# A change to a kernel

A Trainium2 kernel in Tile. Each change is traced through the code before it is run; then its result is given, and at the end why.

## The reference

~~~python
import numpy as np
import jax
import jax.numpy as jnp
def _softmax(x, axis=-1):
    return jax.nn.softmax(x, axis=axis)
def _gelu(x):
    return jax.nn.gelu(x, approximate=True)
def _silu(x):
    return jax.nn.silu(x)
def _sigmoid(x):
    return jax.nn.sigmoid(x)
def _layernorm(x, axis=-1, eps=1e-5):
    m = jnp.mean(x, axis=axis, keepdims=True)
    v = jnp.var(x, axis=axis, keepdims=True)
    return (x - m) / jnp.sqrt(v + eps)
def _scatter_add(tgt, idx, src, axis=0):
    return tgt.at[idx].add(src)
def _segment_sum(src, seg, n):
    return jax.ops.segment_sum(src, seg, n)
kernel_name = 'mk_adj_resnorm_d2_adj_512_050c91'
def setup_inputs(seed: int = 0):
    np.random.seed(seed)
    _w = jnp.asarray
    def _rec_inputs():
        import jax
        import jax.numpy as jnp
        _gk = jax.random.key(seed)
        x = -0.0002928 + 1 * jax.random.normal(jax.random.fold_in(_gk, 1), (3327, 512), jnp.float32)
        _a = jax.random.bernoulli(jax.random.fold_in(_gk, 2), 0.00961827, (3327, 3327))
        _af = _a.astype(jnp.float32)
        adj = _af
        return x, adj
    x, adj = _rec_inputs()
    def _L0_gnn_setup():
        import jax, jax.numpy as jnp
        import numpy as np
        N = 8192
        D = 512
        L = 2
        NEG_SLOPE = 0.01
        def _gat_layer(x, W, adj):
            proj = x @ W
            Wh, Ws = jnp.split(proj, 2, axis=-1)
            scores = Wh @ Ws.T
            a = jax.nn.softmax(scores, axis=-1) * adj
            out = a @ Wh
            out = out + x
            return jax.nn.leaky_relu(out, NEG_SLOPE)
        key = jax.random.key(seed)
        k1, k2, k3 = jax.random.split(key, 3)
        inputs = jax.random.normal(k1, (N, D), dtype=jnp.float32)
        adj = jax.random.randint(k2, (N, N), 0, 2).astype(jnp.float32)
        W_stack = jax.random.normal(k3, (L, D, 2 * D), dtype=jnp.float32) * (1.0 / np.sqrt(D))
        return {'inputs': inputs, 'adj': adj, 'W_stack': W_stack}
    _L0_gnn_all = _L0_gnn_setup()
    _L0_gnn_in = {k: v for k, v in _L0_gnn_all.items() if k in ('W_stack', )}
    del _L0_gnn_all
    def _L1_gnn_setup():
        import jax, jax.numpy as jnp
        import numpy as np
        def _bin_sign(v):
            return jnp.sign(v)
        def _bin_sign_z(v):
            return jnp.maximum(jnp.sign(v), 0.0)
        key = jax.random.key(seed)
        k1, k2, k3 = jax.random.split(key, 3)
        N, D_IN, D_OUT = (8192, 512, 512)
        x = jax.random.normal(k1, (N, D_IN), dtype=jnp.float32)
        support = jax.random.uniform(k2, (N, N), dtype=jnp.float32)
        weight = jax.random.normal(k3, (D_OUT, D_IN), dtype=jnp.float32)
        return {'x': x, 'support': support, 'weight': weight}
    _L1_gnn_all = _L1_gnn_setup()
    _L1_gnn_in = {k: v for k, v in _L1_gnn_all.items() if k in ('weight', )}
    del _L1_gnn_all
    return {
        "x": x,
        "adj": adj,
        "L0_gnn_W_stack": _L0_gnn_in["W_stack"],
        "L1_gnn_weight": _L1_gnn_in["weight"],
    }
def reference(x, adj, L0_gnn_W_stack, L1_gnn_weight):
    import jax
    import jax.numpy as jnp
    def _L0_gnn_ref(inputs, adj, W_stack):
        import jax, jax.numpy as jnp
        import numpy as np
        N = 8192
        D = 512
        L = 2
        NEG_SLOPE = 0.01
        def _gat_layer(x, W, adj):
            proj = x @ W
            Wh, Ws = jnp.split(proj, 2, axis=-1)
            scores = Wh @ Ws.T
            a = jax.nn.softmax(scores, axis=-1) * adj
            out = a @ Wh
            out = out + x
            return jax.nn.leaky_relu(out, NEG_SLOPE)
        x = inputs
        for l in range(W_stack.shape[0]):
            x = _gat_layer(x, W_stack[l], adj)
        return x
    def _L1_gnn_ref(x, support, weight):
        import jax, jax.numpy as jnp
        import numpy as np
        def _bin_sign(v):
            return jnp.sign(v)
        def _bin_sign_z(v):
            return jnp.maximum(jnp.sign(v), 0.0)
        bw = _bin_sign(weight)
        ba = _bin_sign_z(x)
        xw = ba @ bw.T
        out = support @ xw
        return jax.nn.relu(out)
    x = _layernorm(x + _L0_gnn_ref(x, adj, L0_gnn_W_stack), axis=-1)
    x = _layernorm(x + _L1_gnn_ref(x, adj, L1_gnn_weight), axis=-1)
    return x
_drawn_inputs = setup_inputs
def setup_inputs(seed=0):
    import zlib
    import numpy as np
    out = dict(_drawn_inputs(seed))
    spreads = {}
    factors = {}
    for name, (base, spread) in spreads.items():
        noise = np.random.default_rng([zlib.crc32(name.encode()), seed]).standard_normal(out[name].shape)
        drawn = base * np.exp(spread * noise) if base else spread * noise
        out[name] = jnp.asarray(drawn.astype(out[name].dtype))
    for name, factor in factors.items():
        out[name] = (out[name] * factor).astype(out[name].dtype)
    return out
~~~

## The kernel

This version passes the check below. Parts that the changes do not touch are left out, as marked.

~~~python
from contextlib import ExitStack
import concourse.bass as bass
import concourse.tile as tile
from concourse import mybir
from concourse.bass import ts
from concourse.masks import make_identity
from concourse._compat import with_exitstack
F32 = mybir.dt.float32
F16 = mybir.dt.float16
F8 = mybir.dt.float8e4
BF16 = mybir.dt.bfloat16
I32 = mybir.dt.int32
# ... lines 13 to 16 left out
P = 128
# ... lines 18 to 20 left out
HW = CW // 2
# ... lines 22 to 27 left out
QUADS = ((1, 2, 3, 4, 5), (1, 2, 3, 4, 5))
# ... lines 29 to 47 left out
):
    nc = tc.nc
    N, D = x.shape
    L = w_stack.shape[0]
# ... lines 52 to 55 left out
    NQ = NT // 2
# ... lines 57 to 69 left out
    keep = ctx.enter_context(tc.tile_pool(name="keep", bufs=1))
    ring = ctx.enter_context(tc.tile_pool(name="ring", bufs=2))
    ops = ctx.enter_context(tc.tile_pool(name="ops", bufs=2))
    small = ctx.enter_context(tc.tile_pool(name="small", bufs=4))
    ps_ch = ctx.enter_context(tc.tile_pool(name="ps_ch", bufs=3, space=PSUM))
    ps_acc = ctx.enter_context(tc.tile_pool(name="ps_acc", bufs=4, space=PSUM))
    ps_tr = ctx.enter_context(tc.tile_pool(name="ps_tr", bufs=1, space=PSUM))
    LOOK = 2 * NQ + 5
    SBUFS = LOOK + 4
    def slot(shape, dtype, name):
        return ring.tile(shape, dtype, tag="s", bufs=SBUFS, name=name)
# ... lines 81 to 101 left out
    deg = keep.tile([P, NQ, HW], F8, name="deg")
    nc.vector.memset(deg.rearrange("p g i -> p (g i)").bitcast(F32), 0.0)
    dull = keep.tile([P, 2 * HW], F8, name="dull")
# ... lines 105 to 112 left out
    adj_d = tc.dram_tile([NQ, P, NQ, 2, HW], F8, name="adj_d")
# ... lines 114 to 120 left out
    def load_rows(eng, dst, src, r):
        cut = r - r % 16
        engines = eng if isinstance(eng, tuple) else (eng,)
# ... lines 124 to 127 left out
    def load_laid(eng, dst, src, n):
        full = n // B
        cut = (n - full * B) // 16 * 16
        for a in range(P // B):
            if full:
                eng.dma_start(
# ... lines 134 to 136 left out
            for lo, hi in ((0, cut), (cut, n - full * B)):
                if lo < hi:
                    eng.dma_start(
# ... lines 140 to 150 left out
    def seven(lane, name, multiply, c11, c12, c21, c22):
        pool, tag = lane
        bank, held = {}, {}
# ... lines 154 to 157 left out
        def copied(i, b):
            if not held:
                two = slot([P, 2, HW], F32, f"h_{name}")
                held.update(zip(("p5", "u2"), (two[:, 0], two[:, 1])))
            nc.scalar.copy(held[i], bank[b])
# ... lines 163 to 167 left out
        return [
# ... lines 169 to 171 left out
            lambda: (product(3, "Y", False), add(c12, bank["Y"], held["u2"])),
            lambda: (product(7, "Z", False), add(c22, bank["Z"], held["p5"])),
# ... lines 174 to 178 left out
    def sums_by(eng, *of):
        return [
            lambda to=to, a=a, b=b, op=op: eng.tensor_tensor(to, a, b, op) for to, a, b, op in of
        ]
    def left_sums(a11, a12, a21, a22, s1, s2, s3, s4, eng=nc.vector):
        return sums_by(
            eng, (s1, a21, a22, ALU.add), (s2, s1, a11, ALU.subtract),
            (s3, a11, a21, ALU.subtract), (s4, a12, s2, ALU.subtract),
# ... lines 187 to 194 left out
        for w, _ in todo:
# ... lines 196 to 205 left out
        at = [
            ((i + 0.5) / len(part), n, do) if callable(do) else (do[0], n, do[1])
            for n, part in enumerate(lists) for i, do in enumerate(part)
        ]
        for _, _, do in sorted(at, key=lambda e: e[:2]):
# ... lines 211 to 229 left out
    def quad_sums(l, i, pair0, pair1):
# ... lines 231 to 234 left out
        held = [slot([P, 4, P], F32, f"xh{e}_{l}_{i}") for e in range(2)]
        at = {n: held[n // 4][:, n % 4] for n in range(6)}
# ... lines 237 to 240 left out
        def sub(to, a, b, eng=nc.gpsimd):
            eng.tensor_tensor(to, a, b, ALU.subtract)
        def add(to, a, b, eng=nc.gpsimd):
            eng.tensor_tensor(to, a, b, ALU.add)
# ... lines 245 to 317 left out
    def sums_w(l):
        wsum_of[l] = ops.tile([P, 4, 2, HD], F32, tag="gb", bufs=1, name=f"wsum_{l}")
# ... lines 320 to 340 left out
    def project(l, pre):
# ... lines 342 to 356 left out
        def transpose_first(lane, pair):
            pool, tag = lane
            if pair == 0:
                xTs[0] = pre.tile([P, KD, CW], F32, tag="xT", bufs=2, name=f"xT_{l}_0")
# ... lines 361 to 369 left out
        def transpose_x_begin(c):
            xTs[c] = pre.tile([P, KD, CW], F32, tag="xT", bufs=2, name=f"xT_{l}_{c}")
# ... lines 372 to 379 left out
        wa = pre.tile([P, KD, D], F32, tag="wa", bufs=1, name=f"wa_{l}")
# ... lines 381 to 395 left out
        m = pre.tile([P, KD, D], F32, tag="m", bufs=1, name=f"m_{l}")
        if l == 0:
            m_of[l] = [m[:, 0:2], m[:, 2:4]]
        msum = pre.tile([P, 4, 2, HD], F32, tag="msum", bufs=1, name=f"msum_{l}")
# ... lines 400 to 404 left out
        def keys(c, a, of):
# ... lines 406 to 409 left out
            def store():
                to = xs_d[l][q]
                eng = nc.sync if q // 2 in QUADS[l] else nc.gpsimd
                for raw in (A11, A12, A22):
                    eng.dma_start(out=to[:, raw], in_=of[raw])
                eng.dma_start(out=to[:, S1 : S2 + 1], in_=of["s12"])
                eng.dma_start(out=to[:, S4 : S3 + 1], in_=of["s34"])
# ... lines 417 to 494 left out
        def sums_m():
            of = left(*m_of[l])
            run(left_sums(
                *(of[i] for i in (A11, A12, A21, A22, S1, S2, S3, S4)),
                eng=nc.gpsimd if l else nc.vector,
# ... lines 500 to 565 left out
    def attention(l, att):
# ... lines 567 to 574 left out
        ga = ops.tile([P, 7, 2, HW], F32, tag="ga", bufs=1, name=f"ga_{l}")
        gb = ops.tile([P, 5, 2, HW], F32, tag="gb", bufs=1, name=f"gb_{l}")
# ... lines 577 to 588 left out
        def query_sums(c):
            def sub(r, a, b, eng=nc.vector):
                eng.tensor_tensor(extra(c, r), a, b, ALU.subtract)
# ... lines 592 to 629 left out
        def quad_scores(c, i):
            mine = halves_of(c)
            w = len(mine) * P
            for q in (2 * i, 2 * i + 1):
                for g in mine:
                    sc[g, q] = slot([P, 2, HW], F32, f"s_{l}_{g}_{q}")
            lo, hi = mine[0], mine[-1]
# ... lines 637 to 642 left out
            def fresh(n):
                at[n] = att.tile([P, w], F32, tag=n, bufs=1, name=f"q{n}_{l}_{c}_{i}")
# ... lines 645 to 673 left out
            for r, b, name in (
                (11, "P", "c10"), (8, "Q", "c21"), (23, "P", "c11"), (14, "Q", "c31"),
                (22, "Q", "u2"), (1, "P", "c30"), (25, "Q", "u3"), (20, "R", "c01"),
                (4, "P", "c20"), (13, "R", "c00"),
            ):
                got.append((place[r] + 0.03, lambda b=b, name=name: keep_as(b, name)))
            for r, b, name, other in (
                (16, "R", "c10", "c10"), (12, "P", "c31", "c31"), (9, "R", "c11", "c11"),
                (21, "Q", "c10", "c10"), (7, "P", "c00", "c00"), (24, "S", "u3", "u3"),
                (6, "P", "c01", "c01"), (5, "Q", "c01", "c01"), (15, "S", "c20", "c20"),
                (18, "P", "c21", "c21"), (2, "Q", "c11", "c11"), (10, "T", "c21", "c21"),
                (17, "V", "c30", "c30"), (0, "T", "c31", "c31"),
            ):
                got.append((
                    place[r] + 0.082, lambda name=name, b=b, other=other: out(name, b, other)
                ))
            got += [
                (place[21] + 0.09, lambda: seed("Q", "u2")),
                (place[6] + 0.09, lambda: more("c30")),
                (4.2, lambda: more("c00")),
            ]
            tops = [(g, q) for q in (2 * i, 2 * i + 1) for g in mine]
            for n, (g, q) in enumerate(tops):
                place_ = ((4.79, 5.49, 5.79, 6.49) if i < NQ // 2 - 1 else (4.35, 4.79, 5.35, 5.79))[n]
                got.append((place_, lambda g=g, q=q: maximum(g, q)))
            for at_, do in got:
                k = int(at_ // 1)
                early.setdefault(v + k, []).append((at_ - k, do))
        def maximum(i, q):
            t = sc[i, q]
            if q == NQ - 1 and pad:
                nc.vector.tensor_scalar(
                    t[:, 1], t[:, 1], there[:, 0:1], there[:, 1:2], ALU.mult, ALU.add
                )
            if q == 1:
                top[i] = att.tile([P, 2, HW], F32, tag=f"top{i % 2}", bufs=1,
                                  name=f"top_{l}_{i}")
                nc.vector.tensor_tensor(top[i], sc[i, 0], t, ALU.max)
            elif q > 1:
                nc.vector.tensor_tensor(top[i], top[i], t, ALU.max)
        def scores(c, q, s):
            if dense(c) and q // 2 in quads:
                if (q % 2, s) == (0, 0):
                    quad_scores(c, q // 2)
                return []
            mine = halves_of(c)
            if s == 0:
                for i in mine:
                    sc[i, q] = slot([P, 2, HW], F32, f"s_{l}_{i}_{q}")
            w = len(mine) * P
            lo, hi = sc[mine[0], q][:, :, :w], sc[mine[-1], q][:, :, HW - w :]
            c11, c21, c12, c22 = lo[:, 0], lo[:, 1], hi[:, 0], hi[:, 1]
            def copied(name, bank):
                ch[name] = att.tile([P, w], F32, tag=name, bufs=1, name=f"{name}_{l}_{c}_{q}")
                nc.scalar.copy(ch[name], ch[bank])
            def z1():
                product(c, q, "Z", A11, B11, True)
                ch["X"] = ps_ch.tile([P, w], F32, tag="ch", name=f"pX_{l}_{c}_{q}")
                nc.scalar.copy(ch["X"], ch["Z"])
            def y5():
                product(c, q, "Y", S1, T1, True)
                copied("p5", "Y")
            def z6():
                product(c, q, "Z", S2, T2, False)
                copied("u2", "Z")
            def y3():
                product(c, q, "Y", S4, B22, False)
            def add12():
                nc.vector.tensor_tensor(c12, ch["Y"], ch["u2"], ALU.add)
            def z7():
                product(c, q, "Z", S3, T3, False)
            def add22():
                nc.vector.tensor_tensor(c22, ch["Z"], ch["p5"], ALU.add)
            def x2():
                product(c, q, "X", A12, B21, False)
                nc.scalar.copy(c11, ch["X"])
            def z4():
                product(c, q, "Z", A22, T4, False)
                nc.scalar.copy(c21, ch["Z"])
            if s == 1:
# ... lines 754 to 760 stand in the diff
                    for i, plan in zip(mine, plans):
                        for (n, at), do in zip(plan, column_max(i)):
                            early.setdefault(v + n, []).append((at, do))
            if s == 0:
                return [(0.06, z1), (0.31, y5), (0.56, z6), (0.81, y3), (0.94, add12)]
            return [
                (0.02, z7), (0.15, add22), (0.35, x2), (0.68, z4),
            ] + [(0.62, lambda i=i: maximum(i, q)) for i in mine[1:]]
        def column_max(g):
            w = HW // B
            part = small.tile([P, w], F32, tag="mxq", bufs=1, name=f"mxq_{l}_{g}")
            quad = small.tile([P, P // B, w], F32, tag="mx4", bufs=1, name=f"mx4_{l}_{g}")
            whole = small.tile([P, w], F32, tag="mx", bufs=1, name=f"mx_{l}_{g}")
            t = top[g]
            folded, turned = t[:, 0], t[:, 1]
            copy = nc.vector.tensor_copy if g < 1 else nc.scalar.copy
            def offsets():
                off[g] = att.tile([P, HW], F32, tag="off", bufs=1, name=f"off_{l}_{g}")
                return off[g]
            def fold():
                nonlocal folded
                if g % 2:
                    folded = att.tile([P, HW], F32, tag="fold", bufs=1, name=f"fold_{l}_{g}")
                nc.vector.tensor_tensor(folded, t[:, 0], t[:, 1], ALU.max)
            def turn():
                nonlocal turned
                if g % 2:
                    turned = offsets()
                nc.vector.transpose(turned, folded)
                nc.vector.reduce_max(
                    part, turned.rearrange("p (r u) -> p r u", u=B), axis=AX.X
                )
            def across():
                for a in range(P // B):
                    copy(quad[:B, a], part[ts(a, B)])
                nc.vector.reduce_max(
                    whole[:B], quad[:B].rearrange("p a r -> p r a"), axis=AX.X
                )
            def along():
                for a in range(1, P // B):
                    copy(whole[ts(a, B)], whole[:B])
            def back():
                to = off[g] if g % 2 else offsets()
                nc.vector.transpose(
                    to.rearrange("p (r u) -> p r u", u=B),
                    whole.unsqueeze(2).to_broadcast([P, w, B]),
                )
                if half_cols(g)[1] < HW:
                    nc.vector.memset(to[:, half_cols(g)[1] :], -FAR)
            return fold, turn, across, along, back
        def load_adj(g, q):
            i0, n = half_cols(g)
            at = att.tile([P, 2, HW], F32, tag="adj", bufs=4, name=f"adj_{l}_{g}_{q}")
            adj[g, q] = at
            def some(j, m, w=HW):
                k = j * N + i0
                if k + m * N <= N * N:
                    return adjT.rearrange("j i -> (j i)")[k : k + m * N].rearrange(
                        "(j i) -> j i", i=N
                    )[:, :w]
                return adjT[j : j + m, i0 : i0 + w]
            j1, j2 = 2 * q * P, (2 * q + 1) * P
            r = rows(2 * q + 1)
            if r == P:
                nc.sync.dma_start(
                    out=at, in_=some(j1, 2 * P).rearrange("(a p) i -> p a i", p=P)
                )
                return
            nc.sync.dma_start(out=at[:, 0], in_=some(j1, P))
            cut = r - r % 16
            nc.sync.dma_start(out=at[:cut, 1], in_=some(j2, cut))
            nc.sync.dma_start(out=at[cut : r - 1, 1], in_=some(j2 + cut, r - 1 - cut))
            nc.sync.dma_start(out=at[r - 1 : r, 1, :n], in_=some(j2 + r - 1, 1, n))
            if n < HW:
                nc.sync.dma_start(out=at[r - 1 : r, 1, n:], in_=some(j2 + r - 2, 1)[:, n:])
            nc.sync.dma_start(out=at[r:, 1], in_=some(j2, P - r))
        def spread(g):
            nc.scalar.copy(beside[l][:, 0], off[g])
        def shift(g, q):
            s = sc[g, q]
            at = beside[l][:, 0:1]
            nc.vector.tensor_tensor(s, s, at.to_broadcast([P, 2, HW]), ALU.subtract)
        def exponential(g, q):
            if q == 0:
                total[g] = att.tile([P, 2, HW], F32, tag="total", name=f"total_{l}_{g}")
                nc.scalar.activation(total[g], sc[g, q], AF.Exp)
            nc.scalar.activation(sc[g, q], sc[g, q], AF.Exp)
        def running(g, q):
            if q > 0:
                nc.vector.tensor_tensor(total[g], total[g], sc[g, q], ALU.add)
        def masked(g, q):
            s = sc[g, q]
            nc.vector.tensor_tensor(s, s, adj[g, q], ALU.mult)
# ... lines 854 to 860 stand in the diff
            for a in range(2):
                nc.gpsimd.tensor_tensor(deg[:, g], deg[:, g], adj[g, q][:, a], ALU.add, saturate=False)
        def keep_blocks(g, q):
            nc.gpsimd.dma_start(out=adj_d[g][:, q], in_=adj.pop((g, q, "b")))
        def exact(g, q):
            at = adj.pop((g, q))
            i = g * NQ + q
            at = at.rearrange("p a i -> p (a i)")
            nc.vector.scalar_tensor_tensor(
                dull, at, 0.0, at, ALU.is_gt, ALU.not_equal, accum_out=cnt[:, i : i + 1],
                saturate=False,
            )
        def sums(g, q, s):
            t = att.tile([P, 3, P], F32, tag="as", bufs=3, name=f"as_{l}_{g}_{q}")
            a11, a21, a12, a22 = s[:, 0, :P], s[:, 0, P:], s[:, 1, :P], s[:, 1, P:]
            s2, s3, s4 = (t[:, i] for i in range(3))
            nc.gpsimd.tensor_tensor(s3, a11, a21, ALU.subtract)
            nc.gpsimd.tensor_tensor(a21, a21, a22, ALU.add)
            nc.gpsimd.tensor_tensor(s2, a21, a11, ALU.subtract)
            nc.gpsimd.tensor_tensor(s4, a12, s2, ALU.subtract)
            asum[g, q] = a11, a12, s2, s3, a21, s4, a22
        def load_ws(g, q):
            t = att.tile([P, 4, HD], F32, tag="ws", bufs=WS, name=f"ws_{l}_{g}_{q}")
            nc.sync.dma_start(out=t, in_=ws_d[l][q])
            ws[g, q] = t
        def values(g, q):
            sc.pop((g, q))
            a = asum.pop((g, q))
            t = ws.pop((g, q))
            w = wh[q]
            b = w[:, 0], w[:, 1], t[:, 1], t[:, 2], t[:, 0], w[:, 2], t[:, 3]
            if q == 0:
                acc[g] = [
                    ps_acc.tile([P, 2, HD], F32, tag="acc", name=f"acc_{l}_{g}_{i}")
                    for i in range(4)
                ]
            def one(i):
                nc.tensor.matmul(
                    acc[g][i // 2][:, i % 2], a[i], b[i],
                    start=(q == 0 and i % 2 == 0), stop=(q == NQ - 1), skip_group_check=True,
                )
            got = [((i + 0.5) / 7, lambda i=i: one(i)) for i in range(7)]
            if q == NQ - 1:
                got += [
                    (at, lambda i=i: take_out(g, i))
                    for i, at in ((1, 0.34), (3, 0.59), (5, 0.91), (6, 1.06))
                ]
            return got
        def take_out(g, i):
            def s(name):
                out_[name] = att.tile([P, HD], F32, tag=f"o{name}", bufs=1,
                                      name=f"o{name}_{l}_{g}")
                return out_[name]
            if i == 1:
                out_[g] = [
                    ring.tile([P, D], F32, tag="h", name=f"h_{l}_{t}") for t in half_tiles(g)
                ]
            lo, hi = (out_.get(g) or (None, None))
            if i == 1:
                nc.scalar.copy(s("p1"), acc[g][0][:, 0])
                nc.vector.tensor_tensor(lo[:, :HD], acc[g][0][:, 1], out_["p1"], ALU.add)
            elif i == 3:
                nc.vector.tensor_tensor(s("u2"), acc[g][1][:, 0], out_["p1"], ALU.add)
                nc.vector.tensor_tensor(s("u3"), acc[g][1][:, 1], out_["u2"], ALU.add)
            elif i == 5:
                c12 = lo[:, HD:]
                nc.vector.tensor_tensor(c12, acc[g][2][:, 0], out_["u2"], ALU.add)
                nc.vector.tensor_tensor(hi[:, HD:], acc[g][2][:, 0], out_["u3"], ALU.add)
                nc.vector.tensor_tensor(c12, acc[g][2][:, 1], c12, ALU.add)
            elif i == 6:
                nc.vector.tensor_tensor(hi[:, :HD], acc[g][3][:, 0], out_["u3"], ALU.add)
        def finish(g):
            sm = total[g][:, 0]
            nc.gpsimd.tensor_tensor(sm, sm, total[g][:, 1], ALU.add)
            pz = beside[l][:, 1].rearrange("p (i r) -> p i r", i=2)
            rz = small.tile([P, 2], F32, tag="rz", name=f"rz_{l}_{g}")
            hs = out_.pop(g)
            mine = half_tiles(g)
            held = {}
            def norm():
                for i in range(2):
                    nc.tensor.transpose(pz[:, i], sm[:, ts(i, P)], ident)
                nc.vector.reduce_sum(rz, pz, axis=AX.X)
                nc.vector.reciprocal(rz, rz)
            def fetch(i):
                t = mine[i]
                span = slice(t * P, t * P + rows(t))
                for name, src in (("xres", x1_d), ("x0", x)) if last else (("xres", x),):
                    xr = ring.tile([P, D], F32, tag="xr", name=f"{name}_{l}_{t}")
                    load_rows(nc.sync, xr, src[span, :], rows(t))
                    held[i, name] = xr
            def scaled(i):
                r = rows(mine[i])
                nc.vector.scalar_tensor_tensor(
                    hs[i][:r], hs[i][:r], rz[:r, i : i + 1], held[i, "xres"][:r],
                    ALU.mult, ALU.add,
                )
            def leaky(i):
                hh = hs[i]
                r = rows(mine[i])
                nc.vector.scalar_tensor_tensor(
                    hh[:r], hh[:r], NEG_SLOPE, hh[:r], ALU.mult, ALU.max
                )
            def stored(i):
                t, hh = mine[i], hs[i]
# ... lines 966 to 972 stand in the diff
                    scaled(i)
                leaky(i)
                stored(i)
            def statistics(i):
                t, hh = mine[i], hs[i]
                r = rows(t)
                st = small.tile([P, 6], F32, tag="bn", name=f"bn_{t}")
                nc.vector.bn_stats(st[:r], hh[:r])
                nc.vector.bn_aggr(mv[:r, t, :], st[:r])
            def signs(i):
                t, hh = mine[i], hs[i]
                r = rows(t)
                top_ = att.tile([P, HD], F16, tag="op1", bufs=1, name=f"ba_{t}")
                nc.vector.tensor_scalar(
                    top_[:r], hh[:r, HD:], mv[:r, t, 0:1], FIELD, ALU.is_gt, ALU.mult
                )
                if g < SOON:
                    to = att.tile([P, HD], F16, tag="ou2", bufs=1, name=f"pk_{t}")
                else:
                    to = packed(t)
                nc.vector.scalar_tensor_tensor(
                    to[:r], hh[:r, :HD], mv[:r, t, 0:1], top_[:r], ALU.is_gt, ALU.add
                )
                if g < SOON:
                    nc.gpsimd.dma_start(out=pk_d[:, t], in_=to)
            def sign(i):
                statistics(i)
                signs(i)
            fetch(0)
            wait = [lambda: None] if g == NQ - 2 else []
            if not last:
                fetch(1)
                return wait + [
                    norm, lambda: scaled(0), lambda: residual(0), lambda: scaled(1),
                    lambda: residual(1),
                ]
            if g < NQ - 3:
                return [
                    norm, lambda: scaled(0), lambda: leaky(0),
                    lambda: (stored(0), fetch(1)), lambda: statistics(0), lambda: signs(0),
                    lambda: scaled(1), lambda: leaky(1), lambda: stored(1),
                    lambda: statistics(1), lambda: signs(1),
                ]
            return wait + [
                norm, lambda: residual(0), lambda: sign(0), lambda: fetch(1), lambda: None,
                lambda: residual(1), lambda: sign(1),
            ] if g < NQ - 1 else [
                norm, lambda: residual(0), lambda: (sign(0), fetch(1)),
                lambda: residual(1), lambda: sign(1),
            ]
        if last:
            wts = {}
            def load_weight(k):
                wts[k] = ring.tile([P, D], F32, tag="h", name=f"wT_{k}")
                nc.sync.dma_start(out=wts[k], in_=weightT[ts(k, P), :])
            for k in range(KD):
                early[4 * k - 24] = [(0.9, lambda k=k: load_weight(k))]
                early[4 * k - 22] = [(0.7, lambda k=k: binary_weight(k, wts.pop(k)))]
            for n, do in enumerate(checks):
                early.setdefault(NQ * SOON + 2 + n, []).append((0.66, do))
            n0, n1 = len(ahead) - LOOK + 1, len(steps)
            some = part(0, 0, SOON) + part(0, SOON, EARLY)
            for n, e in enumerate(some):
                at = n * (n1 - n0) / len(some)
                early.setdefault(n0 + int(at), []).append(
                    (0.15 + 0.75 * (at - int(at)), lambda e=e: aggregate(*e))
                )
            early.setdefault(n1 - 2, []).append((0.9, lambda: constants(0, NT - 2)))
            for n in range(3):
                early.setdefault(n1 - 4 + n, []).append((0.95, lambda n=n: load_h(n)))
        else:
            end = len(ahead) - LOOK
            parts = []
            for i in range(2 * KD):
                h, t = divmod(i, KD)
                early[end - 22 + 2 * i] = [(0.9, lambda h=h, t=t: load_w_laid(l + 1, h, t))]
                early.setdefault(end - 6 + i, []).append(
                    (0.75, lambda h=h, t=t: turn_w(l + 1, h, t))
                )
            def begin_m():
                m_of[l + 1] = [
                    ops.tile([P, 2, D], F32, tag="xs", name=f"m{e}_{l + 1}") for e in range(2)
                ]
            early[end + 3] = [(0.9, lambda: load_w(l + 1, 0))]
            n = len(steps) - end - 3
            early[end + 2] = [(0.2, begin_m)]
            for i, do in enumerate(product_m(l + 1, ch_lane)):
                early.setdefault(end + 3 + i * n // (KD * KD), []).append(
                    (0.3 + 0.4 * (i % 2), do)
                )
            early.setdefault(end + 7, []).append((0.6, lambda: parts.extend(sums_w(l + 1))))
            def turn_first(a):
                if a == 0:
                    x_first[l + 1] = ops.tile(
                        [P, KD, CW], F32, tag="ga", bufs=1, name=f"xT_{l + 1}_0"
                    )
                turn_x(x_first[l + 1], a, laid.pop(0))
            def load_first(a):
                laid.append(slot([P, P // B, P], F32, f"xr_{l + 1}_{a}"))
                load_laid(nc.sync, laid[-1], x1_d[ts(a, P), :], P)
            def keys_of_first(a):
                of, todo = key_sums(l + 1, a, a, x_first[l + 1])
                run(todo)
                keys_first[l + 1, a] = of, []
            laid, n = [], len(steps)
            for a in range(CT):
                early.setdefault(n - 9 + a, []).append((0.9, lambda a=a: load_first(a)))
                early.setdefault(n - 4 + a // 2, []).append((0.45, lambda a=a: turn_first(a)))
            for a in range(CT // 2):
                early.setdefault(n - 2, []).append((0.6 + a / 10, lambda a=a: keys_of_first(a)))
            for i in range(4):
                early.setdefault(end + 7 + i, []).append((0.65, lambda: parts.pop(0)()))
        first = NQ * (NQ - 3) - 4
        mine = [i for i, e in enumerate(steps) if e[1] % L == l]
        late = [i for i in mine if i >= first][::-1]
        alone = list(range(11 - LOOK, -2, 2))
        room = [i for i, e in enumerate(steps[:first]) if e[1] % L != l and 3 <= e[1] < 10]
        places = alone + [
            room[n * len(room) // (len(late) - len(alone))] for n in range(len(late) - len(alone))
        ]
        blocks = {i: steps[i] for i in mine if i < first}
        blocks.update({i: steps[j] for i, j in zip(places, late)})
        later, after = [], []
        for v in range(-LOOK - 4, len(steps)):
            u = v + LOOK
            if 0 <= v + WS - 1 < len(steps):
                load_ws(*steps[v + WS - 1])
            if 0 <= v + 4 < len(steps):
                load_adj(*steps[v + 4])
            if v + 4 in blocks and (v + 4 < 0 or blocks[v + 4] != steps[v + 4]):
                load_adj(*blocks[v + 4])
            if 0 <= u + 2 < len(ahead):
                c, q, h = ahead[u + 2]
                if h == 0:
                    load_xs(c, q)
            if u == -4:
                load_gs(0, 0, 7)
            c, i = divmod(u, 2 * NQ)
            if 0 <= c < NC - 1 and 22 <= i < 25:
                load_gs(c + 1, 2 * i - 44, 1 if i == 24 else 2)
            if dense(c) and i == 0 and quads:
                for n, at, do in query_sums(c):
                    early.setdefault(v + n, []).append((at, do))
            work, after = after, []
            if 0 <= c < NC - 1 and i == 2 * NQ - 1:
                work += [
                    (at, lambda c=c, n=n: load_gs(c + 1, n)) for n, at in ((5, 0.43), (6, 0.8))
                ]
            if 0 <= v + 3 < len(steps):
# ... lines 1122 to 1134 stand in the diff
                    (0.6, lambda: narrow(*of)), (0.61, lambda: degrees(*of)),
                    (0.66, lambda: exact(*of)),
                ]
                after.append((0.5, lambda of=of: keep_blocks(*of)))
            if later and (last or v + 2 not in blocks or len(later) > 5 - v % NQ // 2):
                work += [(0.8, later.pop(0))]
            if 0 <= u < len(ahead):
                work += scores(*ahead[u])
            if v >= 0:
                work += values(*steps[v])
            work += early.get(v, [])
            for _, do in sorted(work, key=lambda e: e[0]):
                do()
            if v >= 0 and steps[v][1] == NQ - 1:
                later += finish(steps[v][0])
            if last:
                load_products(v)
        if not last:
            for do in later:
                do()
            return
        some = part(1, 0, EARLY) + part(2, 0, EARLY)
        for n, do in enumerate(later):
            do()
            for e in some[20 * n : 20 * n + 20]:
                aggregate(*e)
        finale(att)
    JL = 4
    NS = -(-NQ // JL)
    SOON = NQ - 3
    EARLY = NQ - 1
    pk, ah, po, whole = {}, {}, {}, {}
    def packed(t):
        return pk[t // 4][:, t % 4]
    def load_products(v):
        n = v - NQ * SOON - NQ
        if n == -1:
            for j in (5, 6):
                pk[j] = slot([P, 4, HD], F16, f"pk_{j}")
            if rows(NT - 1) < P:
                nc.gpsimd.memset(packed(NT - 1), 0.0)
        if 0 <= n < SOON:
            if n % 2 == 0:
                pk[n // 2] = pk.get(n // 2) or slot([P, 4, HD], F16, f"pk_{n // 2}")
            a = n % 2 * 2
            nc.sync.dma_start(
                out=pk[n // 2][:, a : a + 2], in_=pk_d[:, 2 * n : 2 * n + 2]
            )
        n = v - NQ * (NQ - 2) - 5
        if 0 <= n < NS:
            load_aggregate(0, n)
        n = v - NQ * NQ + 3 * NS
        if 0 <= n < 3 * NS:
            load_aggregate(1 + n // NS, n % NS)
    def part(g, lo, hi):
        if g == NQ - 1:
            return [(g, p, a, e) for e in range(2) for p in range(lo, hi) for a in range(2)]
        return [(g, p, a, e) for p in range(lo, hi) for a in range(2) for e in range(2)]
    def load_aggregate(g, s):
        n = min(JL, NQ - s * JL)
        t = slot([P, JL, 2, HW], F8, f"ahl_{g}_{s}")
        nc.sync.dma_start(out=t[:, :n], in_=adj_d[g][:, s * JL : s * JL + n])
        for p in range(n):
            ah[g, s * JL + p] = t[:, p]
    def aggregate(g, p, a, e):
        if (p, a, e) == (0, 0, 0):
            pool, tag = tr_lane if g % 4 == 3 else ch_lane
            if g == NQ - 1:
                po[g] = [pool.tile([P, HW], F32, tag=tag, name=f"agg_{g}_{k}") for k in range(2)]
            else:
                whole[g] = pool.tile([P, 2, HW], F32, tag=tag, name=f"agg_{g}")
                po[g] = [whole[g][:, 0], whole[g][:, 1]]
        begin = (p, a) == (0, 0) and (e == 0 or g == NQ - 1)
        nc.tensor.matmul(
            po[g][e], packed(2 * p + a)[:, ts(e, P)], ah[g, p][:, a],
            start=begin, stop=(p, a) == (NQ - 1, 1), skip_group_check=True,
        )
    r_of, h_of, pw, out_of, late = {}, {}, {}, {}, {}
    def constants(lo, hi):
        if lo == 0:
            late["nmr"] = small.tile([P, NT], F32, tag="nmr", bufs=1, name="nmr")
            late["near"] = small.tile([P, 1], F32, tag="near", bufs=1, name="near")
# ... lines 1217 to 1232 left out
    def checks_of():
        def exact_all():
            late["bad"] = small.tile([P, 2], F32, tag="bad", bufs=1, name="bad")
# ... lines 1236 to 1249 left out
        def across():
            flag = small.tile([1, 1], F32, tag="flag", bufs=1, name="flag")
            late["flag"] = small.tile([1, 1], I32, tag="flag_i", bufs=1, name="flag_i")
# ... lines 1253 to 1258 left out
    def finale(att):
# ... lines 1260 to 1328 left out
        work = [(3.6, lambda: cut(2)), (3.72, lambda: part_two(2))]
        for g in range(3, NQ):
            todo = part(g, 0, NQ)
            work += [
# ... lines 1333 to 1335 left out
            if g + 1 < NQ:
                work += [
                    (g + s / NS, lambda g=g, s=s: load_aggregate(g + 1, s)) for s in range(NS)
                ]
            if g < g0:
                work += [(g + 1.0, lambda g=g: cut(g)), (g + 1.06, lambda g=g: part_two(g))]
        for t in range(NT):
            at = first + gap * t
            at = {NT - 6: NQ - 1.46, NT - 4: NQ - 0.52, NT - 3: NQ - 0.38}.get(t, at)
            if t % 2 == 0 and t >= 6:
                work.append((at - 2.0, lambda t=t: load_h(t // 2)))
            if t >= 4:
                work.append((min(at - 1.0, g0), lambda t=t: standard(t)))
            if t < NT - 2:
                work += [
# ... lines 1351 to 1355 left out
        work += [
# ... lines 1357 to 1360 left out
        work.append((g0 - 1.4, lambda: flagged.append(
            nc.values_load(late["flag"][0:1, 0:1], min_val=0, max_val=2 * CW)
        )))
        for _, do in sorted(work, key=lambda e: e[0]):
# ... lines 1365 to 1377 left out
        with cmp.Else():
            for t in range(NT):
# ... lines 1380 to 1408 left out
                h = h_of[t] = att.tile([P, D], F32, tag="adj", bufs=4, name=f"hf_{t}")
# ... lines 1410 to 1414 left out
    for l in range(L):
        with tc.tile_pool(name=f"pre{l}", bufs=1, reuse_waits="tile") as pre:
            with tc.manual_schedule():
                project(l, pre)
        with tc.tile_pool(name=f"att{l}", bufs=2, reuse_waits="tile") as att:
# ... lines 1420 to 1447 left out
~~~

## The check

Each version is built for the chip and then run in the instruction-level simulator with its race detector on. The run must end, and the outputs must be finite and agree with the reference within bounds. A version can fail by a data race, a semaphore race, a deadlock, NaN or inf, wrong values, a read of memory that it has not written, or a refusal by the build. The simulator fills memory that was never written with NaN and refuses most reads of bytes that still belong to an earlier tile. Tile gives a tile its slot at its first write; tiles of one tag take their slots in the order in which the code first writes them, while other ready work may be reordered; a deadlock over slots is found when the kernel is built. The race detector takes semaphore waits and drains, with what follows from them, as order. Queue order serves between TensorE's matmuls and transposes, except in the row-tile case below; on another engine it does not order a compute instruction's write after an earlier compute instruction's read, whatever the distance. It also counts as data races, when nothing orders them, two engines on one PSUM bank and 32-partition quadrant, reads included; two matmuls from different row tiles of one tiling mode into one bank and quadrant; and two Pool instructions in which different Q7 cores both read or both write the same 16 partitions, the cores being counted from each operand's start partition. A wait on an engine's compute instruction covers its earlier compute instructions. Most reads of SBUF or PSUM bytes last written under another tensor's name are refused, padding included.

## Change 1, to the kernel above

~~~diff
--- before.py
+++ after.py
@@ -754,7 +754,7 @@
                 after.append((-0.05, lambda: maximum(mine[0], q)))
                 if q == NQ - 1:
                     plans = [
-                        ((1, -0.04), (1, 0.2), (1, 0.6), (2, 0.16), (2, 0.17)) if mine[0] == 0
+                        ((1, -0.04), (1, 0.2), (1, 0.97), (2, 0.16), (2, 0.17)) if mine[0] == 0
                         else ((1, -0.04), (1, 0.2), (1, 0.7), (2, 0.02), (2, 0.3)),
                         ((2, 0.68), (5, 0.83), (6, 0.83), (7, 0.83), (8, 0.83)),
                     ]
@@ -854,7 +854,7 @@
             sums(g, q, s)
         def narrow(g, q):
             t = adj[g, q, "b"] = att.tile(
-                [P, 2, HW], F8, tag="adj_b", bufs=2, name=f"ab_{l}_{g}_{q}"
+                [P, 2, HW], F8, tag="adj_b", bufs=3, name=f"ab_{l}_{g}_{q}"
             )
             nc.scalar.copy(t, adj[g, q], saturate=False)
         def degrees(g, q):
@@ -966,7 +966,8 @@
                 r = rows(t)
                 span = slice(t * P, t * P + r)
                 if last:
-                    nc.vector.tensor_tensor(hh[:r], hh[:r], held[i, "x0"][:r], ALU.add)
+                    eng = nc.gpsimd if g < NQ - 3 else nc.vector
+                    eng.tensor_tensor(hh[:r], hh[:r], held[i, "x0"][:r], ALU.add)
                 load_rows(nc.gpsimd, h_d[span, :] if last else x1_d[span, :], hh, r)
             def residual(i):
                 if last:
@@ -1122,13 +1123,12 @@
                 s3 = steps[v + 3]
                 if not any(s3):
                     work.append((-0.02, lambda: spread(0)))
-                at = 0.12 if v >= 0 else 0.33 if v < -2 else 0.45
-                work += [(0.0, lambda: shift(*s3)), (at, lambda: exponential(*s3))]
+                work += [(0.25, lambda: shift(*s3)), (0.75, lambda: exponential(*s3))]
                 if s3[1] == NQ - 1 and s3[0] + 1 < NQ:
                     work.append((0.9, lambda: spread(s3[0] + 1)))
             if 0 <= v + 2 < len(steps):
                 s2 = steps[v + 2]
-                work += [(0.2, lambda: running(*s2)), (0.48, lambda: masked(*s2))]
+                work += [(0.56, lambda: running(*s2)), (0.48, lambda: masked(*s2))]
             if v + 2 in blocks:
                 of = blocks[v + 2]
                 work += [
~~~

### Trace

1. The diff, hunk by hunk.
 - `plans`, first tuple: `across` for g=0 moves from (1, 0.6) to (1, 0.97). It touches `mx4`, `mx` and `mxq`.
 - `narrow`: tag `adj_b` goes from 2 to 3 bufs of `[P, 2, HW]` F8.
 - `stored`, last layer only: the `x0` add runs on GpSimd for g < NQ-3, on `hh` and `held[i, "x0"]`.
 - Step loop, s3: `shift` moves from 0.0 to 0.25, and `exponential` from 0.12/0.33/0.45 to 0.75. They touch `sc`, `beside` and `total`.
 - Step loop, s2: `running` moves from 0.2 to 0.56, while `masked` stays at 0.48.

2. Hunk 1. Emission order for g=0 is fold (1, -0.04), turn (1, 0.2), across (1, 0.97), along (2, 0.16), back (2, 0.17). Could `along` read `whole` before `across` writes it? No: a key of 0.97 in trip v+1 is still emitted before anything in trip v+2. The g=1 plan starts at (2, 0.68) and its `turn` is at 5, so the bufs=1 tiles `mxq`, `mx4` and `mx` are not needed again before `back` of g=0. Closed by the tuple itself.

3. Hunk 2. Does a third buffer fit? N=3327 gives NT=26 and NQ=13. Three P-row pieces of HW = 2·128 columns (`half_tiles` yields two tiles) make one F8 tile 2·256 = 512 bytes per partition. Correction: the tile has two pieces of 256 columns, not three; 512 bytes stands. The growth is small, and the total cannot be formed because pool lines are left out. An extra slot only relaxes the wait of `narrow` on the DMA in `keep_blocks`.

4. Hunk 3. `hh` is a `ring` tile and `held[i, "x0"]` another, both F32 in SBUF. The Trainium skill's GPSIMD page forbids only PSUM operands for that engine, and neither operand is in PSUM. `fetch(i)` writes `x0` for the item before `stored(i)`. For g < 10 the list is `leaky(0)`, `stored(0)`, `statistics(0)`. The VectorE write of `hh`, the GpSimd add, the DMA out and the `bn_stats` read are all tracked accesses of named tiles, so cross-engine waits are generated. The op is an F32 add on either engine, so the value is kept. Closed.

5. Hunk 4, s3 pair. In one trip `shift` at 0.25 still precedes `exponential` at 0.75. `spread(0)` at -0.02 precedes the first shift, and `spread(s3[0] + 1)` at 0.9 follows the last shift of g. The next consumer of `sc[g, q]` is `masked` in trip v+1, since s3 of trip v is s2 of trip v+1. Nothing is read early. At q=0, `total[g]` is filled by Exp from `sc` before the in-place Exp. Closed.

6. Hunk 4, s2 pair. `for _, do in sorted(work, key=lambda e: e[0])` now emits `masked(*s2)` at 0.48 before `running(*s2)` at 0.56. Does `running` need the unmasked exponential?
 - `masked` does `nc.vector.tensor_tensor(s, s, adj[g, q], ALU.mult)` in place, then reaches `sums(g, q, s)`.
 - `running` does `total[g] += sc[g, q]` for q > 0, reading the same tile. `sc` is popped only in `values`, two trips later, so the read succeeds.
 - The reference is `softmax(scores) * adj`: the denominator covers all keys, and the mask comes afterwards.

7. Trips by hand, g=0.
 - q=0: `total` = Exp of all 256 keys, unmasked, correct. `running` does nothing.
 - q=1: `sc` becomes exp·adj with about 1% of entries nonzero. `sums` then overwrites a21 with a21+a22 on GpSimd. `running` adds those values, so about 99% of the terms are missing, and queries in the second half count a22 twice.
 - q=6 and q=12: the same.
 `finish` takes `total`, sums it over partitions, takes the reciprocal and scales `hs`. The row sum holds block 0 in full plus about 1% of the other twelve.

8. Is this a race instead? `running` on VectorE reads bytes that `sums` writes on GpSimd, both through the named tile. The read is emitted after the write, so it waits for it, and the order is definite. `sums` writes only a21 of `sc`, and later matmul reads stay behind it.

9. Could the wrong sum give inf? The numerator's keys are a subset of those in the denominator, and block 0 stays unmasked. Scores have a spread near 22, so block 0's best key lies some tens below the maximum at most in typical rows, above fp32 underflow. The result is finite but far off. Where the true weight is nearly zero, the false one is of order one, and that moves `out` by about the size of Wh, visible after layernorm.

10. Weighing. Hunks 1 to 3 and the s3 timing close. The space total is unseen but grows by only 512 bytes. The swap of `running` and `masked` is certain on every schedule, for both layers and all q > 0. Forecast: the build and the run complete, and the outputs disagree because the softmax denominator is summed after masking.

Verdict before the run: it gives wrong values (chance of passing: 2 in 100).

### Result

The version produced NaN or inf.

~~~text
NonfiniteError: rz_1_0_12586 has 126 nonfinite elements, 98.4375%
~~~

## Trying a fix

Steps 6 and 7 found it: `running` at 0.56 follows `masked` at 0.48. For `rz_1_0` (layer 1, g=0), the 126 nonfinite elements, 98.4375% of 128 read, are most likely reciprocals of zero: masking removed the large terms and block 0 underflowed, against step 9's estimate.

~~~diff
--- before.py
+++ after.py
@@ -1129,5 +1129,5 @@
             if 0 <= v + 2 < len(steps):
                 s2 = steps[v + 2]
-                work += [(0.56, lambda: running(*s2)), (0.48, lambda: masked(*s2))]
+                work += [(0.46, lambda: running(*s2)), (0.48, lambda: masked(*s2))]
             if v + 2 in blocks:
                 of = blocks[v + 2]
~~~

At 0.46 `running` adds the full exponential, written at 0.75 of the trip before, and `masked` multiplies at 0.48, still ahead of `exact` at 0.66, which may pop the same `adj`. Each denominator again holds the maximum key's term. No tile is added, and the build already accepted the third `adj_b` buffer. The remaining risk is a race or deadlock later in layer 1, where the GpSimd add of `x0` first runs after `rz_1_0`; its accesses are tracked and start at partition 0. Chance of passing: 88 in 100.

The patched version passed the check.

The run confirms that adding `sc` to `total` ahead of the in-place mask removes the nonfinite values (the patched version was not run on a chip). It cures the fault and adds no extra order. It gives up only the slot 0.56 for `running`; moving `masked` past 0.56 but below `exact` at 0.66 is another place to mend. No hunk was tested alone, and how the denominator reached zero remains likely, not shown.

## Why change 1 failed

The deciding rule is in the reference: `softmax(...) * adj` sums before masking. Before the change, keys 0.2 and 0.48 kept that order. Tile's dependencies follow the emitted order and keep whichever one the code states. A chip would be harmed too: it would compute the same wrong denominator. The likely path to zero (not run) is layer 0's wrong output widening layer 1's scores.

The trace in hindsight. Steps 6 and 7 reached the real cause. Step 9 chose the wrong outcome, and step 10 and the verdict took it over: the run did not get as far as comparing outputs. Step 9 argued "The numerator's keys are a subset of those in the denominator" and "The result is finite", using a score spread of about 22. That subset argument holds in exact arithmetic. It ignores the cancellation in `s2`, `s3` and `s4` and in `take_out`, where `out_["u2"]` and `out_["u3"]` carry one query half's products into the other's result.

Nor did it feed the wrong layer-0 output through layer 1's scores, although `for l in range(L)` runs both. There the true maximum is subtracted while its exponential of 1 may be masked away, so nothing bounds the total above zero before `reciprocal`.

Step 4's claim that the page forbids only PSUM operands was too wide, though it did not affect the result.

To carry over. When a reordering makes a softmax denominator miss its maximum term, ask whether it can reach zero before the reciprocal, and carry the wrong output through every later layer, rounding in cancelling sums included, before forecasting finite values.
